# A change to a kernel

A Trainium2 kernel in Tile for eight cores. Each change is traced through the code before it is run; then its result is given, and at the end why.

## The inputs

From the reference program:

~~~python
kernel_name = 'mk_prb_d1_jaxref_r8_58dbd1'
~~~

The reference program's inputs, by name, type and shape, before any split over the cores:

~~~text
L0_attn_x: bfloat16 [16, 512, 128]
L0_attn_ln_g: bfloat16 [128]
L0_attn_ln_b: bfloat16 [128]
L0_attn_Wq: bfloat16 [128, 128]
L0_attn_bq: bfloat16 [128]
L0_attn_Wk: bfloat16 [128, 128]
L0_attn_bk: bfloat16 [128]
L0_attn_Wv: bfloat16 [128, 128]
L0_attn_bv: bfloat16 [128]
L0_ffn_router_w: bfloat16 [8, 128]
L0_ffn_expert_bias: bfloat16 [8]
L0_ffn_w1: bfloat16 [8, 256, 128]
L0_ffn_w3: bfloat16 [8, 256, 128]
L0_ffn_w2: bfloat16 [8, 128, 256]
L0_ffn_sw1: bfloat16 [2, 256, 128]
L0_ffn_sw3: bfloat16 [2, 256, 128]
L0_ffn_sw2: bfloat16 [2, 128, 256]
~~~

## The kernel

This version passes the check below. Lines that stand in the diff are not repeated here, as marked.

~~~python
import ml_dtypes
import numpy as np
from concourse import mybir
import concourse.bass as bass
F32 = mybir.dt.float32
BF = mybir.dt.bfloat16
I32 = mybir.dt.int32
U32 = mybir.dt.uint32
AF = mybir.ActivationFunctionType
ALU = mybir.AluOpType
AX = mybir.AxisListType
EPS = 1e-5
SAFE_BOUND = 64.0
def input_shard_spec():
    return {"L0_attn_x": (("core_a", "core_b", "hbm"), None, None)}
def _consts():
    p = np.arange(128)
    ident = np.eye(128)
    blockones = (p[:, None] // 8 == np.arange(16)[None, :]).astype(np.float64)
    sel = np.zeros((128, 64))
    for j in range(4):
        for c in range(9):
# ... lines 23 to 31 stand in the diff
    out = outs[0]
    x = ins["L0_attn_x"]
    bfc_np, fc_np = _consts()
    bfc_d = nc.inline_tensor(bfc_np, name="bf_consts")
    fc_d = nc.inline_tensor(fc_np, name="f_consts")
    cw_d = nc.dram_tensor("cw_dram", [8, 1024], BF)
    with tc.sbuf_pool(name="sb", bufs=1) as sb, tc.sbuf_pool(name="work", bufs=2) as wk, tc.sbuf_pool(
        name="pp", bufs=6
    ) as pp, tc.psum_pool(name="psS", bufs=2) as psS, tc.psum_pool(name="psB", bufs=1) as psB:
        x_sb = sb.tile([128, 2, 4, 128], BF, name="x_sb")
        for b in range(2):
# ... lines 43 to 69 stand in the diff
        bv = sb.tile([1, 128], BF, name="bv")
        nc.gpsimd.dma_start(out=bv[:], in_=ins["L0_attn_bv"][:].rearrange("(o p) -> o p", o=1))
        rw_n = sb.tile([8, 128], BF, name="rw_n")
        nc.gpsimd.dma_start(out=rw_n[:], in_=ins["L0_ffn_router_w"][:, :])
        eb = sb.tile([128, 8], BF, name="eb")
# ... lines 75 to 130 stand in the diff
            if k == 0:
                fps[b] = psB.tile([128, 4, 128], F32, name="fp", tag="f")
            u = order[k]
            for qt in range(4):
                nc.tensor.matmul(
                    fps[b][:, qt],
                    lhsT=gg[:, b, u, qt * 128 : qt * 128 + 128],
                    rhs=w2T[:, u % 2, u // 2],
                    start=(k == 0 and qt == 0),
                    stop=(k == 19),
                    skip_group_check=True,
                )
# ... lines 143 to 239 stand in the diff
                        np_[:, t, i],
                        lhsT=sq[:, i, t // 4, (t % 4) * 128 : (t % 4) * 128 + 128],
                        rhs=blk,
# ... lines 243 to 263 stand in the diff
            for b in range(2):
                for h in range(16):
                    j, g = h // 4, h % 4
                    r = slice(32 * j, 32 * j + 32)
                    for qp in range(2):
                        s2 = psS.tile([128, 2, 512], F32, name="s2", tag="S")
# ... lines 270 to 276 stand in the diff
            cmt = sb.tile([16, 2, 4, 128], BF, name="cmt")
            for b in range(2):
                cp = psB.tile([16, 4, 128], BF, name="cmp", tag="m0")
                for qt in range(4):
                    nc.tensor.transpose(cp[:, qt], cmb[:, b, qt], ident)
                nc.vector.tensor_copy(cmt[:, b], cp[:])
# ... lines 283 to 390 stand in the diff
~~~

## The check

Each version is built for the chip and then run in the instruction-level simulator with its race detector on. The run must end, and the outputs must be finite and agree with the reference within bounds. A version can fail by a data race, a semaphore race, a deadlock, NaN or inf, wrong values, a read of memory that it has not written, or a refusal by the build. The simulator fills memory that was never written with NaN and refuses most reads of bytes that still belong to an earlier tile. Tile gives a tile its slot at its first write; tiles of one tag take their slots in the order in which the code first writes them, while other ready work may be reordered; a deadlock over slots is found when the kernel is built.

## Change 1, to the kernel above

~~~diff
--- before.py
+++ after.py
@@ -23,9 +23,8 @@
             sel[32 * j + c, 16 * j + c] = 1.0
     bfc = np.concatenate([ident, blockones, sel], axis=1).astype(ml_dtypes.bfloat16)
     mk = (p[:, None] % 32 // 8 == np.arange(4)[None, :]).astype(np.float32)
-    on = (p[:, None] % 32 == 8 * ((np.arange(4)[None, :] + 1) % 4)).astype(np.float32)
     iota = np.tile(np.arange(8, dtype=np.float32)[None, :], (128, 1))
-    fc = np.concatenate([mk, on, 1.0 - on, iota, np.eye(128)], axis=1).astype(np.float32)
+    fc = np.concatenate([mk, iota, np.eye(128)], axis=1).astype(np.float32)
     return bfc, fc
 def kernel(tc, ins, outs):
     nc = tc.nc
@@ -43,27 +42,27 @@
             nc.sync.dma_start(out=x_sb[:, b], in_=x[b].rearrange("(p j) d -> p j d", p=128))
         bfc = sb.tile([128, 208], BF, name="bfc")
         nc.scalar.dma_start(out=bfc[:], in_=bfc_d[:, :])
-        fc = sb.tile([128, 148], F32, name="fc")
-        nc.scalar.dma_start(out=fc[:], in_=fc_d[:, :])
+        fc = sb.tile([128, 140], F32, name="fc")
         ident, blk, sel = bfc[:, 0:128], bfc[:, 128:144], bfc[:, 144:208]
-        identf = fc[:, 20:148]
+        kmask, iota8, identf = fc[:, 0:4], fc[:, 4:12], fc[:, 12:140]
         w1T = sb.tile([128, 20, 128], BF, name="w1T")
         w3T = sb.tile([128, 20, 128], BF, name="w3T")
         w2T = sb.tile([128, 2, 10, 128], BF, name="w2T")
         xrT = sb.tile([128, 2, 512], BF, name="xrT")
+        wqkv = sb.tile([128, 3, 128], BF, name="wqkv")
         def tload(dst, src):
             nc.sync.dma_start(out=dst, in_=src, transpose=True)
         tload(w1T[:, 16:20].rearrange("p t h -> p (t h)"), ins["L0_ffn_sw1"].rearrange("e h d -> (e h) d"))
         tload(w1T[:, 0:8].rearrange("p t h -> p (t h)"), ins["L0_ffn_w1"][0:4].rearrange("e h d -> (e h) d"))
+        nc.sync.dma_start(out=fc[:], in_=fc_d[:, :])
+        for i, n in enumerate(("L0_attn_Wq", "L0_attn_Wk", "L0_attn_Wv")):
+            nc.sync.dma_start(out=wqkv[:, i], in_=ins[n][:, :])
+        tload(w1T[:, 8:16].rearrange("p t h -> p (t h)"), ins["L0_ffn_w1"][4:8].rearrange("e h d -> (e h) d"))
         tload(xrT[:].rearrange("p b t -> p (b t)"), x.rearrange("b t d -> (b t) d"))
-        tload(w1T[:, 8:16].rearrange("p t h -> p (t h)"), ins["L0_ffn_w1"][4:8].rearrange("e h d -> (e h) d"))
         tload(w3T[:, 16:20].rearrange("p t h -> p (t h)"), ins["L0_ffn_sw3"].rearrange("e h d -> (e h) d"))
         tload(w3T[:, 0:16].rearrange("p t h -> p (t h)"), ins["L0_ffn_w3"].rearrange("e h d -> (e h) d"))
         tload(w2T[:, :, 8:10].rearrange("p a e d -> p a (e d)"), ins["L0_ffn_sw2"].rearrange("e d h -> (e d) h"))
         tload(w2T[:, :, 0:8].rearrange("p a e d -> p a (e d)"), ins["L0_ffn_w2"].rearrange("e d h -> (e d) h"))
-        wqkv = sb.tile([128, 3, 128], BF, name="wqkv")
-        for i, n in enumerate(("L0_attn_Wq", "L0_attn_Wk", "L0_attn_Wv")):
-            nc.scalar.dma_start(out=wqkv[:, i], in_=ins[n][:, :])
         vecs = sb.tile([128, 3], BF, name="vecs")
         for i, n in enumerate(("L0_attn_ln_g", "L0_attn_ln_b", "L0_attn_bq")):
             nc.gpsimd.dma_start(out=vecs[:, i : i + 1], in_=ins[n][:].rearrange("(p o) -> p o", o=1))
@@ -75,56 +74,65 @@
         nc.gpsimd.dma_start(
             out=eb[:], in_=ins["L0_ffn_expert_bias"][:].rearrange("(o p) -> o p", o=1).to_broadcast([128, 8])
         )
-        onesb = sb.tile([128, 128], BF, name="onesb")
-        nc.vector.memset(onesb[:], 1.0)
         epsc = sb.tile([128, 2], F32, name="epsc")
         nc.vector.memset(epsc[:, 0:1], EPS)
         nc.vector.memset(epsc[:, 1:2], EPS * EPS)
+        onesb = sb.tile([128, 128], BF, name="onesb")
+        nc.vector.memset(onesb[:], 1.0)
         vp = sb.tile([128, 2, 4, 16, 32], BF, name="vp")
         nc.gpsimd.memset(vp[:], 0.0)
         nc.gpsimd.memset(vp[:, :, :, :, 8:9], 1.0)
-        warm = sb.tile([128, 1], F32, name="warm")
-        nc.scalar.activation(warm[:], epsc[:, 0:1], AF.Sqrt)
+        warm = sb.tile([128, 2], F32, name="warm")
+        nc.scalar.activation(warm[:, 0:1], epsc[:, 0:1], AF.Sqrt)
         mv = sb.tile([128, 2, 4, 2], F32, name="mv")
         rs = sb.tile([128, 2, 2, 4], F32, name="rs")
         xn = sb.tile([128, 2, 4, 128], BF, name="xn")
         xb = sb.tile([128, 2, 4, 128], BF, name="xb")
         xnT = sb.tile([128, 2, 512], BF, name="xnT")
         xaT = sb.tile([128, 2, 512], BF, name="xaT")
-        def norm(b):
+        def stats(b):
+            sts = []
             for j in range(4):
-                st = wk.tile([128, 6], F32, name="st")
+                st = wk.tile([128, 6], F32, name="st%d" % j)
                 nc.vector.bn_stats(st[:], x_sb[:, b, j])
-                nc.vector.bn_aggr(mv[:, b, j], st[:])
+                sts.append(st)
+                if j:
+                    nc.vector.bn_aggr(mv[:, b, j - 1], sts[j - 1][:])
+            nc.vector.bn_aggr(mv[:, b, 3], sts[3][:])
             nc.scalar.activation(rs[:, b, 0], mv[:, b, :, 1], AF.Sqrt, bias=epsc[:, 0:1])
             nc.scalar.activation(rs[:, b, 1], mv[:, b, :, 1], AF.Sqrt, bias=epsc[:, 1:2], scale=1.0 + EPS)
-            nc.vector.reciprocal(rs[:, b], rs[:, b])
-            for kind, dst, dT in ((0, xn, xnT), (1, xb, xaT)):
-                tp = psB.tile([128, 512], BF, name="tp", tag="m%d" % kind)
-                for j in range(4):
-                    nc.vector.tensor_scalar(
-                        dst[:, b, j], x_sb[:, b, j], mv[:, b, j, 0:1], rs[:, b, kind, j : j + 1], ALU.subtract, ALU.mult
-                    )
-                    nc.tensor.transpose(tp[:, j * 128 : j * 128 + 128], dst[:, b, j], ident)
-                if kind == 0:
-                    nc.vector.tensor_copy(dT[:, b], tp[:])
-                else:
-                    nc.vector.tensor_scalar(dT[:, b], tp[:], vecs[:, 0:1], vecs[:, 1:2], ALU.mult, ALU.add)
-        sg = sb.tile([128, 2, 20, 512], BF, name="sg")
-        gg = sg
+        def norm_rows(b, kind):
+            dst = (xn, xb)[kind]
+            for j in range(4):
+                nc.vector.tensor_scalar(
+                    dst[:, b, j], x_sb[:, b, j], mv[:, b, j, 0:1], rs[:, b, kind, j : j + 1], ALU.subtract, ALU.mult
+                )
+        tps = {}
+        def norm_t(b, kind, tag):
+            tp = tps[b, kind] = psB.tile([128, 512], BF, name="tp", tag=tag)
+            for j in range(4):
+                nc.tensor.transpose(tp[:, j * 128 : j * 128 + 128], (xn, xb)[kind][:, b, j], ident)
+        def norm_evac(b, kind):
+            if kind == 0:
+                nc.vector.tensor_copy(xnT[:, b], tps[b, 0][:])
+            else:
+                nc.vector.tensor_scalar(xaT[:, b], tps[b, 1][:], vecs[:, 0:1], vecs[:, 1:2], ALU.mult, ALU.add)
+        gg = sb.tile([128, 2, 20, 512], BF, name="gg")
         order = [16, 17, 18, 19] + list(range(16))
-        def ffn_h1(b, pair):
+        xcw = sb.tile([128, 8, 2, 512], BF, name="xcw")
+        def ffn_h1(s):
+            b, pair = s // 10, s % 10
             hp = psS.tile([128, 2, 512], F32, name="hp", tag="S")
             u = order[2 * pair]
             for i in range(2):
                 nc.tensor.matmul(hp[:, i], lhsT=w1T[:, u + i], rhs=xnT[:, b], start=True, stop=True)
-            nc.scalar.activation(sg[:, b, u : u + 2], hp[:], AF.Silu)
-        xcw = sb.tile([128, 8, 2, 512], BF, name="xcw")
-        def ffn_h3(b, u):
-            h3 = psB.tile([128, 512], F32, name="h3", tag="h3")
+            nc.scalar.activation(gg[:, b, u : u + 2], hp[:], AF.Silu)
+        def ffn_h3(b, k, tag="h3"):
+            u = order[k]
+            h3 = psB.tile([128, 512], F32, name="h3", tag=tag)
             rhs = xnT[:, b] if u >= 16 else xcw[:, u // 2, b]
             nc.tensor.matmul(h3[:], lhsT=w3T[:, u], rhs=rhs, start=True, stop=True)
-            nc.vector.tensor_tensor(gg[:, b, u], h3[:], sg[:, b, u], ALU.mult)
+            nc.vector.tensor_tensor(gg[:, b, u], h3[:], gg[:, b, u], ALU.mult)
         base = sb.tile([128, 2, 4, 128], F32, name="base")
         fps = {}
         def ffn_w2(b, k):
@@ -143,97 +151,107 @@
             if k == 19:
                 nc.vector.tensor_tensor(base[:, b], fps[b][:], x_sb[:, b], ALU.add)
         qT = sb.tile([128, 2, 512], BF, name="qT")
+        qx = sb.tile([128, 3, 2, 512], BF, name="qx")
         kT = sb.tile([128, 2, 512], BF, name="kT")
-        qg = sb.tile([128, 4, 2, 512], BF, name="qg")
         kg = sb.tile([128, 4, 2, 512], BF, name="kg")
-        def qkv(b):
-            pq = psB.tile([128, 512], F32, name="pq", tag="m0")
+        def QG(g, b, cols, r):
+            return qT[r, b, cols] if g == 0 else qx[r, g - 1, b, cols]
+        def q_part(b, tag):
+            pq = psB.tile([128, 512], F32, name="pq", tag=tag)
             nc.tensor.matmul(pq[:], lhsT=wqkv[:, 0], rhs=xaT[:, b], start=True, stop=True)
             nc.vector.tensor_scalar(qT[:, b], pq[:], vecs[:, 2:3], 8.0**-0.5, ALU.add, ALU.mult)
-            pk = psB.tile([128, 512], F32, name="pk", tag="m1")
+            for g in range(3):
+                nc.sync.dma_start(out=qx[:, g, b], in_=qT[:, b])
+        def k_part(b, tag):
+            pk = psB.tile([128, 512], F32, name="pk", tag=tag)
             nc.tensor.matmul(pk[:], lhsT=wqkv[:, 1], rhs=xaT[:, b], start=True, stop=True)
             nc.vector.tensor_copy(kT[:, b], pk[:])
-            pv = psB.tile([128, 4, 128], F32, name="pv", tag="m0")
+            for g in range(4):
+                nc.vector.tensor_scalar(kg[:, g, b], kT[:, b], kmask[:, g : g + 1], None, ALU.mult)
+        def v_part(b, tag):
+            pv = psB.tile([128, 4, 128], F32, name="pv", tag=tag)
             for kt in range(4):
                 nc.tensor.matmul(
                     pv[:, kt], lhsT=xaT[:, b, kt * 128 : kt * 128 + 128], rhs=wqkv[:, 2], start=True, stop=False
                 )
                 nc.tensor.matmul(pv[:, kt], lhsT=onesb[0:1, :], rhs=bv[:], start=False, stop=True)
             nc.vector.tensor_copy(vp[:, b, :, :, 0:8], pv[:].rearrange("p k (h d) -> p k h d", d=8))
-            for g in range(4):
-                nc.vector.tensor_scalar(
-                    kg[:, g, b], kT[:, b], fc[:, g : g + 1], fc[:, 4 + g : 5 + g], ALU.mult, ALU.add
-                )
-                nc.vector.tensor_scalar(qg[:, g, b], qT[:, b], fc[:, 8 + g : 9 + g], None, ALU.mult)
-        def router():
-            rp = psB.tile([128, 512], BF, name="rp", tag="m1")
+        bc = lambda ap, sh: ap.to_broadcast(sh)
+        rt = {}
+        def router_a(tag):
+            rp = psB.tile([128, 512], BF, name="rp", tag=tag)
             nc.tensor.transpose(rp[:, 0:8], rw_n[:], ident[0:8, 0:8])
-            rwT = sb.tile([128, 8], BF, name="rwT")
-            nc.vector.tensor_copy(rwT[:], rp[:, 0:8])
-            lp = psB.tile([128, 9, 8], F32, name="lp", tag="m1")
+            rt["rwT"] = sb.tile([128, 8], BF, name="rwT")
+            nc.vector.tensor_copy(rt["rwT"][:], rp[:, 0:8])
+        def router_b(tag):
+            rwT = rt["rwT"]
+            lp = psB.tile([128, 9, 8], F32, name="lp", tag=tag)
             for t in range(8):
                 lhs = xrT[:, t // 4].rearrange("d (p j) -> d j p", j=4)[:, t % 4]
                 nc.tensor.matmul(lp[:, t], lhsT=lhs, rhs=rwT[:], start=True, stop=True)
             nc.tensor.matmul(lp[:, 8], lhsT=onesb[:], rhs=rwT[:], start=True, stop=True)
-            bc = lambda ap, sh: ap.to_broadcast(sh)
             S = [128, 8, 8]
             srw = sb.tile([128, 8], F32, name="srw")
             nc.vector.tensor_copy(srw[:], lp[:, 8])
             lg = sb.tile(S, F32, name="lg")
-            t1 = sb.tile(S, F32, name="t1")
+            t1 = rt["t1"] = sb.tile(S, F32, name="t1")
             mu = mv[:].rearrange("p b j s -> p (b j) s")[:, :, 0:1]
             nc.vector.tensor_tensor(t1[:], bc(mu, S), bc(srw[:].unsqueeze(1), S), ALU.mult)
             nc.vector.tensor_tensor(lg[:], lp[:, 0:8], t1[:], ALU.subtract)
-            for b in range(2):
-                nc.vector.tensor_tensor(
-                    lg[:, 4 * b : 4 * b + 4],
-                    lg[:, 4 * b : 4 * b + 4],
-                    bc(rs[:, b, 0].unsqueeze(2), [128, 4, 8]),
-                    ALU.mult,
-                )
+            nc.vector.tensor_tensor(
+                lg[:].rearrange("p (b j) e -> p b j e", b=2),
+                lg[:].rearrange("p (b j) e -> p b j e", b=2),
+                bc(rs[:, :, 0].unsqueeze(3), [128, 2, 4, 8]),
+                ALU.mult,
+            )
             nc.vector.tensor_tensor(lg[:], lg[:], bc(eb[:].unsqueeze(1), S), ALU.add)
             mx = sb.tile(S, F32, name="mx")
             ix = sb.tile(S, U32, name="ix")
             for t in range(8):
                 nc.vector.max(mx[:, t], lg[:, t])
-                nc.vector.max_index(ix[:, t], mx[:, t], lg[:, t])
-            ixf = sb.tile([128, 8, 2], F32, name="ixf")
-            nc.vector.tensor_copy(ixf[:], ix[:, :, 0:2])
             df = sb.tile([128, 8], F32, name="df")
             nc.vector.tensor_tensor(df[:], mx[:, :, 0], mx[:, :, 1], ALU.subtract)
-            th = sb.tile([128, 8], F32, name="th")
+            th = rt["th"] = sb.tile([128, 8], F32, name="th")
             nc.scalar.activation(th[:], df[:], AF.Tanh, scale=0.5)
+            for t in range(8):
+                nc.vector.max_index(ix[:, t], mx[:, t], lg[:, t])
+            ixf = rt["ixf"] = sb.tile([128, 8, 2], F32, name="ixf")
+            nc.vector.tensor_copy(ixf[:], ix[:, :, 0:2])
+        def router_c(tag):
+            S = [128, 8, 8]
+            t1, th, ixf = rt["t1"], rt["th"], rt["ixf"]
             w12 = sb.tile([128, 2, 8], F32, name="w12")
+            cw = sb.tile(S, F32, name="cw")
+            cwb = sb.tile([128, 8, 8], BF, name="cwb")
+            iota = iota8.unsqueeze(1)
+            nc.vector.tensor_tensor(cw[:], bc(iota, S), bc(ixf[:, :, 0:1], S), ALU.is_equal)
+            nc.vector.tensor_tensor(t1[:], bc(iota, S), bc(ixf[:, :, 1:2], S), ALU.is_equal)
             nc.vector.tensor_scalar(w12[:, 0], th[:], 0.5, 0.5, ALU.mult, ALU.add)
             nc.vector.tensor_scalar(w12[:, 1], th[:], -0.5, 0.5, ALU.mult, ALU.add)
-            cw = sb.tile(S, F32, name="cw")
-            cwb = sb.tile(S, BF, name="cwb")
-            iota = fc[:, 12:20].unsqueeze(1)
-            for i, dst in ((0, cw), (1, t1)):
-                nc.vector.tensor_tensor(dst[:], bc(iota, S), bc(ixf[:, :, i : i + 1], S), ALU.is_equal)
-                nc.vector.tensor_tensor(dst[:], dst[:], bc(w12[:, i].unsqueeze(2), S), ALU.mult)
-            nc.vector.tensor_tensor(cwb[:], cw[:], t1[:], ALU.add)
-            cp = psB.tile([64, 128], BF, name="cp", tag="m1")
-            nc.tensor.transpose(cp[:], cwb[:].rearrange("p t e -> p (t e)"), ident)
+            nc.vector.tensor_tensor(cw[:], cw[:], bc(w12[:, 0].unsqueeze(2), S), ALU.mult)
+            nc.vector.tensor_tensor(t1[:], t1[:], bc(w12[:, 1].unsqueeze(2), S), ALU.mult)
+            nc.vector.tensor_tensor(cwb[:].rearrange("p e t -> p t e"), cw[:], t1[:], ALU.add)
+            cp = psB.tile([64, 128], BF, name="cp", tag=tag)
+            nc.tensor.transpose(cp[:], cwb[:].rearrange("p e t -> p (e t)"), ident)
             cs = sb.tile([64, 128], BF, name="cs")
             nc.vector.tensor_copy(cs[:], cp[:])
-            dv = cw_d[:, :].rearrange("e (t p) -> t e p", t=8)
-            for t in range(8):
-                nc.sync.dma_start(out=dv[t], in_=cs[8 * t : 8 * t + 8, :])
-            cwB = sb.tile([128, 8, 2, 512], BF, name="cwB")
+            nc.sync.dma_start(out=cw_d[:, :].rearrange("e (t p) -> (e t) p", t=8), in_=cs[:])
+            cwB = sb.tile([128, 2, 8, 512], BF, name="cwB")
             for b in range(2):
                 nc.sync.dma_start(
-                    out=cwB[:, :, b], in_=cw_d[:, 512 * b : 512 * b + 512].unsqueeze(0).to_broadcast([128, 8, 512])
+                    out=cwB[:, b], in_=cw_d[:, 512 * b : 512 * b + 512].unsqueeze(0).to_broadcast([128, 8, 512])
                 )
             for b in range(2):
                 for e in range(8):
-                    nc.gpsimd.tensor_tensor(xcw[:, e, b], xnT[:, b], cwB[:, e, b], ALU.mult)
+                    nc.gpsimd.tensor_tensor(xcw[:, e, b], xnT[:, b], cwB[:, b, e], ALU.mult)
         flag = sb.tile([1, 1], I32, name="flag")
-        def bound():
-            sq = sb.tile([128, 2, 2, 512], BF, name="sq")
-            nc.gpsimd.tensor_tensor(sq[:, 0], qT[:], qT[:], ALU.mult)
-            nc.gpsimd.tensor_tensor(sq[:, 1], kT[:], kT[:], ALU.mult)
-            np_ = psB.tile([128, 8, 2, 16], F32, name="np", tag="m0")
+        sq = sb.tile([128, 2, 2, 512], BF, name="sq")
+        bd = {}
+        def squares(b):
+            nc.gpsimd.tensor_tensor(sq[:, 0, b], qT[:, b], qT[:, b], ALU.mult)
+            nc.gpsimd.tensor_tensor(sq[:, 1, b], kT[:, b], kT[:, b], ALU.mult)
+        def bound_a(tag):
+            np_ = psB.tile([128, 8, 2, 16], F32, name="np", tag=tag)
             for t in range(8):
                 for i in range(2):
                     nc.tensor.matmul(
@@ -243,21 +261,22 @@
                         start=True,
                         stop=True,
                     )
-            nm = sb.tile([128, 32], F32, name="nm")
-            nc.vector.tensor_reduce(nm[:], np_[:].rearrange("p t i h -> p (i h) t"), op=ALU.max, axis=AX.X)
-            tp = psB.tile([32, 128], F32, name="nmT", tag="m0")
-            nc.tensor.transpose(tp[:], nm[:], identf)
-            cm = sb.tile([32, 1], F32, name="cm32")
-            nc.vector.tensor_reduce(cm[:], tp[:], op=ALU.max, axis=AX.X)
-            rp = psB.tile([1, 32], F32, name="rowp", tag="m0")
-            nc.tensor.matmul(rp[:], lhsT=cm[:], rhs=identf[0:32, 0:32], start=True, stop=True)
+            bd["nm"] = sb.tile([128, 32], F32, name="nm")
+            nc.vector.tensor_reduce(bd["nm"][:], np_[:].rearrange("p t i h -> p (i h) t"), op=ALU.max, axis=AX.X)
+        def bound_b(tag):
+            tp = psB.tile([32, 128], F32, name="nmT", tag=tag)
+            nc.tensor.transpose(tp[:], bd["nm"][:], identf)
+            bd["cm"] = sb.tile([32, 1], F32, name="cm32")
+            nc.vector.tensor_reduce(bd["cm"][:], tp[:], op=ALU.max, axis=AX.X)
+        def bound_c(tag):
+            rp = psB.tile([1, 32], F32, name="rowp", tag=tag)
+            nc.tensor.matmul(rp[:], lhsT=bd["cm"][:], rhs=identf[0:32, 0:32], start=True, stop=True)
             row = sb.tile([1, 32], F32, name="row")
             nc.vector.tensor_copy(row[:], rp[:])
             nc.vector.tensor_tensor(row[:, 0:16], row[:, 0:16], row[:, 16:32], ALU.mult)
             bm = sb.tile([1, 1], F32, name="bm")
             nc.vector.tensor_reduce(bm[:], row[:, 0:16], op=ALU.max, axis=AX.X)
-            nc.vector.tensor_scalar(bm[:], bm[:], SAFE_BOUND * SAFE_BOUND, None, ALU.is_le)
-            nc.vector.tensor_copy(flag[:], bm[:])
+            nc.vector.tensor_scalar(flag[:], bm[:], SAFE_BOUND * SAFE_BOUND, None, ALU.is_le)
         def true_max():
             cmx = sb.tile([128, 2, 4, 16], F32, name="cmx")
             cmb = sb.tile([128, 2, 4, 16], BF, name="cmb")
@@ -270,7 +289,7 @@
                         for i in range(2):
                             q0 = (2 * qp + i) * 128
                             nc.tensor.matmul(
-                                s2[:, i], lhsT=qg[r, g, b, q0 : q0 + 128], rhs=kg[r, g, b], start=True, stop=True
+                                s2[:, i], lhsT=QG(g, b, slice(q0, q0 + 128), r), rhs=kg[r, g, b], start=True, stop=True
                             )
                         nc.vector.tensor_reduce(cmx[:, b, 2 * qp : 2 * qp + 2, h], s2[:], op=ALU.max, axis=AX.X)
             nc.vector.tensor_scalar(cmb[:], cmx[:], -1.0, None, ALU.mult)
@@ -283,108 +302,183 @@
             for h in range(16):
                 j, g = h // 4, h % 4
                 r = 32 * j + 8 * ((g + 1) % 4)
+                rr = slice(r, r + 1)
+                qd = qT[rr] if g == 0 else qx[rr, g - 1]
                 nc.sync.dma_start(
-                    out=qg[r : r + 1, g].rearrange("p b t -> p (b t)"),
-                    in_=cmt[h : h + 1].rearrange("p b q t -> p (b q t)"),
+                    out=qd.rearrange("p b t -> p (b t)"), in_=cmt[h : h + 1].rearrange("p b q t -> p (b q t)")
+                )
+                nc.sync.dma_start(
+                    out=kg[rr, g].rearrange("p b (c t) -> p (b c) t", t=128),
+                    in_=onesb[rr, :].unsqueeze(1).to_broadcast([1, 8, 128]),
                 )
         outt = sb.tile([128, 2, 4, 4, 4, 8], BF, name="outt")
-        def attn(b, g, filler):
-            av = psB.tile([128, 512], F32, name="av", tag="m0")
-            for kt in range(4):
-                ps = []
-                for jp in range(2):
-                    s = psS.tile([128, 2, 512], F32, name="s", tag="S")
-                    for i in range(2):
-                        r = slice(32 * (2 * jp + i), 32 * (2 * jp + i) + 32)
-                        nc.tensor.matmul(
-                            s[:, i],
-                            lhsT=kg[r, g, b, kt * 128 : kt * 128 + 128],
-                            rhs=qg[r, g, b],
-                            start=True,
-                            stop=True,
-                        )
-                    p = pp.tile([128, 2, 512], BF, name="p")
-                    nc.scalar.activation(p[:], s[:], AF.Exp)
-                    ps.append(p)
-                for f in filler:
-                    if next(f, None) is None:
-                        pass
-                for j in range(4):
+        yall = sb.tile([128, 2, 4, 4, 4, 8], F32, name="yall")
+        ptiles, avt = {}, {}
+        tiles = [(b, qh, g, kp, jp) for b in range(2) for qh in range(2) for g in range(4) for kp in range(2) for jp in range(2)]
+        def scores(t):
+            b, qh, g, kp, jp = tiles[t]
+            s = psS.tile([128, 2, 2, 256], F32, name="s", tag="S")
+            for k2 in range(2):
+                for i in range(2):
+                    r = slice(32 * (2 * jp + i), 32 * (2 * jp + i) + 32)
+                    kt = 2 * kp + k2
                     nc.tensor.matmul(
-                        av[32 * j : 32 * j + 32, :],
+                        s[:, i, k2],
+                        lhsT=kg[r, g, b, kt * 128 : kt * 128 + 128],
+                        rhs=QG(g, b, slice(qh * 256, qh * 256 + 256), r),
+                        start=True,
+                        stop=True,
+                    )
+            p = ptiles[t] = pp.tile([128, 2, 2, 256], BF, name="p")
+            nc.scalar.activation(p[:], s[:], AF.Exp)
+        def weighted(t):
+            b, qh, g, kp, jp = tiles[t]
+            if kp == 0 and jp == 0:
+                avt[b, qh, g] = psB.tile([128, 512], F32, name="av", tag="m0")
+            av, p = avt[b, qh, g], ptiles.pop(t)
+            for k2 in range(2):
+                for i in range(2):
+                    j, kt = 2 * jp + i, 2 * kp + k2
+                    nc.tensor.matmul(
+                        av[32 * j : 32 * j + 32, 0:256],
                         lhsT=vp[:, b, kt, 4 * j + g],
-                        rhs=ps[j // 2][:, j % 2],
+                        rhs=p[:, i, k2],
                         start=(kt == 0),
                         stop=(kt == 3),
                         skip_group_check=True,
                     )
-            avs = wk.tile([128, 512], BF, name="avs")
-            nc.vector.tensor_copy(avs[:], av[:])
-            yp = psB.tile([128, 4, 4, 16], F32, name="yp", tag="m1")
-            for qt in range(4):
+            if kp == 1 and jp == 1:
+                avs = wk.tile([128, 256], BF, name="avs")
+                nc.vector.tensor_copy(avs[:], av[:, 0:256])
+                return lambda: finish(b, qh, g, avs)
+        def finish(b, qh, g, avs):
+            yp = psB.tile([128, 2, 4, 16], F32, name="yp", tag="m1")
+            for q in range(2):
                 nc.tensor.matmul(
-                    yp[:, qt].rearrange("p j c -> p (j c)"),
-                    lhsT=avs[:, qt * 128 : qt * 128 + 128],
+                    yp[:, q].rearrange("p j c -> p (j c)"),
+                    lhsT=avs[:, q * 128 : q * 128 + 128],
                     rhs=sel,
                     start=True,
                     stop=True,
                 )
-            rc = wk.tile([128, 4, 4], F32, name="rc")
+            rc = wk.tile([128, 2, 4], F32, name="rc")
             nc.vector.reciprocal(rc[:], yp[:, :, :, 8])
-            yn = wk.tile([128, 4, 4, 8], F32, name="yn%d" % g)
+            qs = slice(2 * qh, 2 * qh + 2)
             nc.vector.tensor_tensor(
-                yn[:], yp[:, :, :, 0:8], rc[:].unsqueeze(3).to_broadcast([128, 4, 4, 8]), ALU.mult
+                yall[:, b, qs, :, g], yp[:, :, :, 0:8], bc(rc[:].unsqueeze(3), [128, 2, 4, 8]), ALU.mult
             )
-            return yn
-        def attn_add(b, g, yn):
-            bs = base[:, b].rearrange("p q (j g d) -> p q j g d", j=4, g=4)
-            nc.vector.tensor_tensor(outt[:, b, :, :, g], yn[:], bs[:, :, :, g], ALU.add)
-        norm(0)
-        ffn_h1(0, 0)
-        ffn_h1(0, 1)
-        norm(1)
-        for pr in range(2, 5):
-            ffn_h1(0, pr)
-        qkv(0)
-        for pr in range(5, 10):
-            ffn_h1(0, pr)
-        qkv(1)
-        router()
-        bound()
-        for pr in range(10):
-            ffn_h1(1, pr)
-        for b in range(2):
-            for k in range(4):
-                ffn_h3(b, order[k])
-        v = nc.values_load(flag[0:1, 0:1], min_val=0, max_val=1)
-        with tc.If(v == 0):
-            true_max()
-        def fill(b):
-            for k in range(4, 20):
-                ffn_h3(b, order[k])
-                ffn_w2(b, k - 4)
-                yield 1
-            for k in range(16, 20):
-                ffn_w2(b, k)
-            yield 1
-        every = sb.tile([128, 2, 8, 512], BF, name="every")
-        f0, f1 = fill(0), fill(1)
-        for b in range(2):
-            pend = []
-            for g in range(4):
-                yn = attn(b, g, [f0, f1][b : b + 1] if g < 3 else [])
-                if g == 3:
-                    for _ in (f0, f1)[b]:
-                        pass
-                pend.append((g, yn))
-                attn_add(b, g, yn) if False else None
-                if g == 3:
-                    for gg_, yy in pend:
-                        attn_add(b, gg_, yy)
-            src = outt[:, b].rearrange("p q j g d -> p (q j g d)")
-            with tc.collective(replica_groups=[list(range(8))], shared_outs=[every[:, b]], sems=1, stream="s%d" % b) as cc:
+            if b == 1 and qh == 1:
+                nc.vector.tensor_tensor(
+                    outt[:, b, qs, :, g],
+                    yall[:, b, qs, :, g],
+                    base[:, b, qs].rearrange("p q (j g d) -> p q j g d", j=4, g=4)[:, :, :, g],
+                    ALU.add,
+                )
+        every = sb.tile([128, 4, 8, 256], BF, name="every")
+        def send(c):
+            b, qh = c // 2, c % 2
+            qs = slice(2 * qh, 2 * qh + 2)
+            src = outt[:, b, qs].rearrange("p q j g d -> p (q j g d)")
+            if c < 3:
+                nc.vector.tensor_tensor(
+                    src,
+                    yall[:, b, qs].rearrange("p q j g d -> p (q j g d)"),
+                    base[:, b, qs].rearrange("p q d -> p (q d)"),
+                    ALU.add,
+                )
+            with tc.collective(replica_groups=[list(range(8))], shared_outs=[every[:, c]], sems=1, stream="s%d" % c) as cc:
                 (recv,) = cc.sems
-                inc = cc.remote_dma_broadcast_einops(every[:, b], src, remote_sem=recv, repeat="R p f -> S p R f")
-                cc.wait_inc(recv, inc, acquire=[every[:, b]])
-            ov = out.rearrange("(r b) (p f) d -> b p r (f d)", b=2, p=128)[b]
-            nc.sync.dma_start(out=ov, in_=every[:, b])
+                inc = cc.remote_dma_broadcast_einops(every[:, c], src, remote_sem=recv, repeat="R p f -> S p R f")
+                cc.wait_inc(recv, inc, acquire=[every[:, c]])
+            ov = out.rearrange("(r b) (p h f) d -> b h p r (f d)", b=2, p=128, h=2)[b, qh]
+            nc.sync.dma_start(out=ov, in_=every[:, c])
+        E = mybir.EngineType
+        with tc.manual_schedule(engines={E.PE, E.Activation, E.DVE}):
+            stats(0)
+            stats(1)
+            nc.scalar.activation(warm[:, 1:2], warm[:, 0:1], AF.Silu)
+            nc.vector.reciprocal(rs[:, 0], rs[:, 0])
+            norm_rows(0, 0)
+            norm_t(0, 0, "m0")
+            norm_evac(0, 0)
+            norm_rows(0, 1)
+            ffn_h1(0)
+            ffn_h1(1)
+            norm_t(0, 1, "m1")
+            norm_evac(0, 1)
+            nc.vector.reciprocal(rs[:, 1], rs[:, 1])
+            norm_rows(1, 1)
+            ffn_h1(2)
+            q_part(0, "m0")
+            k_part(0, "h3")
+            squares(0)
+            norm_t(1, 1, "f")
+            norm_evac(1, 1)
+            ffn_h1(3)
+            norm_rows(1, 0)
+            ffn_h1(4)
+            q_part(1, "m0")
+            k_part(1, "m1")
+            squares(1)
+            ffn_h1(5)
+            norm_t(1, 0, "h3")
+            norm_evac(1, 0)
+            ffn_h1(6)
+            v_part(0, "f")
+            ffn_h1(7)
+            router_a("m1")
+            v_part(1, "m0")
+            ffn_h1(8)
+            ffn_h1(9)
+            bound_a("h3")
+            ffn_h1(10)
+            router_b("f")
+            ffn_h1(11)
+            bound_b("m1")
+            ffn_h1(12)
+            bound_c("m0")
+            ffn_h1(13)
+            ffn_h1(14)
+            router_c("m1")
+            for s in range(15, 20):
+                ffn_h1(s)
+            ffn_h3(0, 0, "h3")
+            ffn_h3(0, 1, "f")
+            ffn_h3(0, 2, "m0")
+            nc.scalar.activation(warm[:, 1:2], warm[:, 0:1], AF.Exp)
+            v = nc.values_load(flag[0:1, 0:1], min_val=0, max_val=1)
+            with tc.If(v == 0):
+                true_max()
+            def fill():
+                for b in range(2):
+                    for k in range(20):
+                        if (b, k) >= (0, 3):
+                            ffn_h3(b, k)
+                        if k >= 4:
+                            ffn_w2(b, k - 4)
+                        if (b, k) >= (0, 3):
+                            yield 1
+                    for k in range(16, 20):
+                        ffn_w2(b, k)
+                        if k % 2:
+                            yield 1
+            NF, filler, done, fin, sent = 41, fill(), 0, [], 0
+            for t in range(len(tiles) + 2):
+                if t < len(tiles):
+                    scores(t)
+                if t >= 2:
+                    f = weighted(t - 2)
+                    for w in fin:
+                        w()
+                    fin = [f] if f else []
+                while done < min(NF, (t + 1) * NF / 60):
+                    next(filler, None)
+                    done += 1
+                for c, ready in ((0, 36), (1, 38), (2, 62)):
+                    if t == ready:
+                        send(c)
+            for w in fin:
+                w()
+            for _ in filler:
+                pass
+            send(3)
~~~

### Trace

1. Hunks, in order.
- `_consts`: `fc` drops the two "on" blocks and becomes 4+8+128 = 140 columns.
- Loads: `fc` and `wqkv` move to the sync queue, and the `w1T[:, 8:16]` transpose now precedes `xrT`.
- `norm` is split into `stats`, `norm_rows`, `norm_t` and `norm_evac`, with PSUM tags as arguments.
- `sg` disappears and `gg` is updated in place.
- `qg` becomes `qT` for g=0 plus three DMA copies in `qx`. The masks stay on `kg` only.
- `router` is split into three parts. `cwb` is laid out expert-major, and one DMA stores it.
- `bound` is split. The flag is written directly as int32.
- `true_max` writes one row of q and a row of ones into `kg`.
- Attention runs over 64 tiles of half query blocks, with `yall`, `finish`, and four `send` chunks in `every`.
- The tail is a `tc.manual_schedule` over PE, Activation and DVE, with 41 filler steps.

2. Constants. `np.concatenate([mk, iota, np.eye(128)], axis=1)` gives columns 0:4, 4:12 and 12:140. The line `kmask, iota8, identf = fc[:, 0:4], fc[:, 4:12], fc[:, 12:140]` matches, and the tile is [128, 140].

3. PSUM total. Tag S holds [128, 2, 512] F32, which is 2 banks, in two slots: 4 banks. Tags m0, m1, h3 and f take one bank each with `bufs=1`: 4 more. The sum is 8, exactly the eight banks the Trainium skill's PSUM page gives. Each matmul output in `s[:, i, k2]` is 256 fp32 inside bank i, so none crosses a bank. Row groups i=0 and i=1 go to different banks of one tile.

4. Norm order. `stats(b)` writes `mv[:, b, 0..3]`, with aggregate j-1 after statistic j and the fourth after the loop. The two Sqrt activations fill `rs[:, b, 0]` and `rs[:, b, 1]`. `nc.vector.reciprocal(rs[:, 0], rs[:, 0])` comes before `norm_rows(0, 0)`, and `rs[:, 1]` is inverted before `norm_rows(1, 1)`. `router_b` uses both halves of `rs` later still. `warm[:, 0:1]` is written before Silu reads it.

5. Does dropping the mask on q change the scores? `kg[:, g, b]` is `kT` times `kmask[:, g]`, so rows of other heads are zero and their q rows contribute 0. In `true_max`, row 8·((g+1)%4) of `kg` becomes one and the matching q row becomes minus the maximum. For g=0 the destination is `qT`, which only g=0 reads in the attention because g=1..3 read `qx`. The scores are consistent.

6. Router layout. `cwb[:].rearrange("p e t -> p t e")` receives the t,e result. The transpose then puts row 8e+t in `cs`, and the store `"e (t p) -> (e t) p"` has the same 64-row order. `cwB[:, b, e]` takes expert e, columns 512b to 512b+511. `xcw[:, e, b]` matches the `xcw[:, u // 2, b]` read.

7. Can the single slots close a cycle under the fixed order? Tag m0 last holds `ffn_h3(0, 2, "m0")`, whose DVE multiply is issued at once, before the first `av`. Each `av` is copied to `avs` in the same `weighted` call as its last matmul, and the next `av` is first written one iteration later. Tag f holds `fps[0]` until its k=19 add. `fps[1]` is first written at filler (1, 4), which is later in the order. No wait points forward here.

8. Filler count. For b=0 the main loop yields for k=3..19, which is 17, and the tail yields at 17 and 19: 19 steps. For b=1 the loop yields 20 and the tail 2: 22 steps. The total is 41, matching `NF`. `base[:, 0]` is written by `ffn_w2(0, 19)` in step 19. `base[:, 1]` is written by `ffn_w2(1, 19)` in step 41.

9. When is each step issued? The loop is `while done < min(NF, (t + 1) * NF / 60)`. At t=0 the limit is 0.68, so one step runs. At t=27 it is 19.13, so `done` reaches 20 and `base[:, 0]` exists. At t=53 it is 36.9, giving 37. At t=57 it is 39.63, giving 40. At t=58 it is 40.32, giving 41. Thus `base[:, 1]` is first written at t=58, after that iteration's `fin` calls.

10. Who reads `base`? `send(0)` at t=36 and `send(1)` at t=38 read b=0, written long before. Tile 31 is weighted at t=33 and finished at t=34, so `yall` for b=0 is also complete. `send(2)` at t=62 reads b=1, written at t=58, and its last finish (tile 47) runs at t=50. These three hold.

11. The fourth chunk does not read `base` in `send`; it reads it in `finish`: `if b == 1 and qh == 1:` adds `base[:, b, qs]` to `yall`. The tile list nests b, qh, g, kp, jp with 2·2·4·2·2 = 64 entries. So b=1, qh=1 begins at 32+16 = 48. Group g=0 is tiles 48..51, g=1 is 52..55, g=2 is 56..59, g=3 is 60..63.

12. Is `base[:, 1]` ready for those? `weighted(51)` runs at t=53 and returns the lambda. It is called in `for w in fin` at t=54, before that iteration's filler. By then 37 steps are done; step 37 is b=1, k=17, meaning `ffn_h3(1, 17)` and `ffn_w2(1, 13)`. `ffn_w2(1, 19)` has not been issued. Group g=1 is tile 55, weighted at t=57 and finished at t=58, again before the filler that issues step 41. Groups g=2 (t=62) and g=3 (after the loop) are in time.

13. Could anything reorder this? The dependency is derived from the order of the code: a read before the write becomes a write-after-read edge, so the add must precede the writer. The DVE is among the manual engines, so its order is as written. The only writer of `base` in the printed code is `nc.vector.tensor_tensor(base[:, b], fps[b][:], x_sb[:, b], ALU.add)`. At t=54 it has run for b=0 only, so bytes `base[:, 1, 2:4]` for group 0 are unwritten and hold the simulator's NaN fill.

14. Remaining places. `every[:, c]` is split by chunk with one stream each, and the output view `(p h f)` selects qh as h, matching rows 4p+2qh+q. `flag` is written by DVE from an fp32 compare into int32 in SBUF before `values_load`. `gg` in place is elementwise over identical bytes.

15. Weighing. The early `finish(1, 1, 0, ...)` is certain on every schedule: it reads `base[:, 1]` four filler steps before its only writer. The `finish` for g=1 repeats it. The NaN would also reach `outt` and `send(3)`, but the unwritten read is met first. The forecast is a read of memory never written, with NaN as the other face of the same fault.

Verdict before the run: it reads memory that it has not written, or goes out of bounds (chance of passing: 4 in 100).

### Result

The version read memory that it had not written, or went out of bounds.

~~~text
concourse.bass_interp.WorkerFailure: Worker process crashed during simulation: 1 (exit code 1), 2 (exit code 1), 3 (exit code 1), 4 (exit code 1), 5 (exit code 1), 6 (exit code 1), 7 (exit code 1), 8 (exit code 1)
Worker 1 raised RuntimeError: Attempt to read data for sbuf tensor base_160 (id: 30) accessed memory that's uninitialized
(The other workers' errors are in this exception's `raised`, and on stderr.)
~~~

## Trying a fix

Step 12 found this fault. The message's `base_160` is the tile `base`: the adds in `finish` for b=1, qh=1, g=0 and g=1 come before step 41 writes `base[:, 1]`. A repair must finish the filler by t=53; pacing it so keeps both adds in their groups.

~~~diff
--- before.py
+++ after.py
@@ -472,5 +472,5 @@
                         w()
                     fin = [f] if f else []
-                while done < min(NF, (t + 1) * NF / 60):
+                while done < min(NF, (t + 1) * NF / 55):
                     next(filler, None)
                     done += 1
~~~

At t=53 the limit is 54·41/55 = 40.25, so step 41 is issued there and writes `base[:, 1]` before the first dependent `finish` at t=54. A divisor of 56 would give 39.54 and be too late. No tile is added, so PSUM stays at 8 banks. The filler only moves earlier, and its steps keep their order among themselves. The remaining risk is a race or wrong value that the stopped run hid. Chance of passing: 85 in 100.

The patched version passed the check.

The run confirms the order: after t=52 the filler has issued 40 steps, and step 41 writes `base[:, 1]` at t=53, before the `finish` at t=54. The patch cures the fault and gives up the slower pace, so filler work bunches earlier. "A repair must finish the filler by t=53" is too strong: deferring the two adds until after step 41 would also do. The patched version was not run on a chip.

## Why change 1 failed

The deciding rule comes from the check: a version can fail by a read of memory that it has not written, as the DVE add's read of `base` does here. Before the change, the g == 3 branch drained the filler of its b with `for _ in (f0, f1)[b]` and only then called `attn_add`, so no add could precede the write of `base`.

On a chip the add would likewise precede the writer in code order, so stale SBUF bytes would enter `outt` and `send(3)` would broadcast them (not run).

The trace in hindsight. The forecast was right. Steps 11 to 13 decided it, and the recount agrees with their numbers. The g=1 repeat at t=58, with 40 steps done, also holds, and the patched version has neither early read. The message does not say which group was met; g=0 comes first in the code, so it is likely that one. Step 7 is wrong on one point: `true_max`, called after `ffn_h3(0, 2, "m0")`, still writes its `cmp` tiles to tag m0, so in code order that h3 tile is not the last holder before the first `av`. Each `cmp` is copied out to `cmt` inside the same arm, so step 7's conclusion and the forecast do not change.

To carry over. When a consumer is moved into a deferred callback beside a rate-paced filler, compute for each loop trip how many filler steps are done and whether the callback runs before or after the filler in that trip.
